# A change to a kernel

A Trainium2 kernel in raw Bass. Each change is traced through the code before it is run; then its result is given, and at the end why.

## The inputs

From the reference program:

~~~python
kernel_name = 'mk_gnn_preln_d2_gnn_r64_2385e5'
~~~

The reference program's inputs, by name, type and shape:

~~~text
x: float32 [50000, 96]
src: int32 [12500]
dst: int32 [12500]
edge_attr_96: float32 [12500, 96]
L0_gnn_W_self: float32 [96, 96]
L0_gnn_W_neigh: float32 [96, 96]
L0_gnn_b: float32 [96]
L1_gnn_W_edge: float32 [96, 96]
L1_gnn_b_edge: float32 [96]
L1_gnn_eps: float32 []
L1_gnn_W1: float32 [96, 96]
L1_gnn_b1: float32 [96]
L1_gnn_W2: float32 [96, 96]
L1_gnn_b2: float32 [96]
~~~

## The kernel

This version passes the check below. Parts that the changes do not touch are left out, as marked.

~~~python
from collections import Counter
from contextlib import ExitStack, contextmanager
import numpy as np
import concourse.bass as bass
from concourse import mybir
N_NODES = 50000
N_EDGES = 12500
H = 96
LN_EPS = 1e-5
P = 128
LAST_ACT = range(5)
RING = 4
ACT_TILES = ((), (), (0, 1), (2, 3), (4, 5), (6, 7))
OWN_TILES = (8, 9)
HALF = 5
UNIT = 2 * HALF
COLS = HALF * P
K1 = H + 1
PAIRS = -(-N_NODES // (UNIT * P))
ROWS = N_NODES // (P * UNIT) * UNIT
SLOTS = -(-N_EDGES // (UNIT * P)) * UNIT * P
ETILES = SLOTS // P
EUNITS = ETILES // UNIT
CHUNKS = 2 * EUNITS
FULL_ROWS = N_EDGES // P
REST = N_EDGES - FULL_ROWS * P
MAP_ROWS = 80
BIG = 1 << 17
f32, bf16, i32 = mybir.dt.float32, mybir.dt.bfloat16, mybir.dt.int32
ALU = mybir.AluOpType
ACT = mybir.ActivationFunctionType
class Tally:
    def __init__(self):
        self.base, self.now, self.per, self.i = Counter(), Counter(), {}, None
    def at(self, name, k=1):
        fixed = self.base[name] + self.now[name] + k
        if self.i is None or not self.per.get(name):
            return fixed
        return self.i * self.per[name] + fixed
    def take(self, name, n=1):
        value = self.at(name)
        self.now[name] += n
        return value
    @contextmanager
    def loop(self, engine, times, per):
        self.base.update(self.now)
        self.now.clear()
        with engine.Fori(0, times) as i:
            self.i, self.per = i, per
            yield i
            for name, n in self.now.items():
                assert n == per.get(name, 0), (name, n, per.get(name))
        self.i, self.per = None, {}
        self.now.clear()
        for name, n in per.items():
            self.base[name] += n * times
LN_TICKS = 12
RSQRT_MAGIC = float(0x5F1FFFF9 - (1 << 22) - (1 << 30))
RSQRT_K, RSQRT_C = 0.703952253, 0.703952253 * 2.38924456
N1_LAST = 2 * PAIRS
F2_LAST = 2 * PAIRS
SIDES = 2 * EUNITS
def build(nc, x, src, dst, edge_attr, w_self, w_neigh, b_self, w_edge, b_edge, eps, w1, b1, w2, b2, out):
    slot_of_node = nc.dram_tensor("slot_of_node", (N_NODES, 1), i32, kind="Internal").ap()
    x_slots = nc.dram_tensor("x_slots", (2 * EUNITS, P, UNIT * H), f32, kind="Internal").ap()
    table = [nc.dram_tensor(f"neigh_table{l}", (SLOTS, H), f32, kind="Internal").ap() for l in range(3)]
    edge_rows = nc.dram_tensor("edge_rows", (SLOTS, H), f32, kind="Internal").ap()
    cont_rows = nc.dram_tensor("cont_rows", (SLOTS,), bf16, kind="Internal").ap()
    with ExitStack() as ctx:
        def sb(name, shape, dt=f32):
            return ctx.enter_context(nc.sbuf_tensor(name, shape, dt))
        def sem(name):
            return ctx.enter_context(nc.semaphore(name))
        ident = sb("ident", [P, P])
        w_raw = sb("w_raw", [H, 5, H])
        WS = sb("WS", [K1, K1])
        WN = sb("WN", [K1, K1])
        WE = sb("WE", [K1, H])
        W1 = sb("W1", [K1, H])
        W1S = sb("W1S", [K1, H])
        W2 = sb("W2", [K1, H])
# ... lines 82 to 93 left out
        R = sb("R", [P, RING, UNIT, H])
        z1 = sb("z1", [P, UNIT, K1])
        z2 = sb("z2", [P, UNIT, K1])
# ... lines 97 to 100 left out
        gb = sb("gb", [K1, COLS])
        state = sb("state", [K1, 2 * SLOTS])
        same = sb("same", [K1, SLOTS], bf16)
        xg = sb("xg", [P, 2, UNIT, H])
        G = sb("G", [P, 2, HALF, H])
        T = sb("T", [P, 2, HALF, H])
        S = sb("S", [K1, 2, COLS])
# ... lines 108 to 115 left out
        F = {f"F{k}": ctx.enter_context(nc.psum_tensor(f"F{k}", [P, 1024], f32)) for k in range(3)}
        Nb = {f"N{k}": ctx.enter_context(nc.psum_tensor(f"N{k}", [P, 512], f32)) for k in range(2)}
        full = {k: sem(f"{k}_full") for k in (*F, *Nb)}
        done = {k: sem(f"{k}_done") for k in (*F, *Nb)}
        z_full = {k: sem(f"{k}_full") for k in ("z1", "z2")}
        z2_act = sem("z2_act")
        shift_ready = sem("shift_ready")
        ln_tick = sem("ln_tick")
        x_in = [sem(f"x_in{b}") for b in range(RING)]
# ... lines 125 to 136 left out
        scanned = sem("scanned")
        deg_done = sem("deg_done")
        t_full = sem("t_full")
        t_out = [sem(f"t_out{u}") for u in range(2)]
# ... lines 141 to 160 left out
        def node_rows(t, pair):
            own = t[0:P * ROWS, :].rearrange("(p r) f -> p r f", p=P)
            return own[:, bass.ds(pair * UNIT, UNIT), :]
        def last_rows(t):
            return t[N_NODES - P * UNIT:N_NODES, :].rearrange("(p r) f -> p r f", p=P)
        def slot_rows(t, chunk):
            return t[bass.ds(chunk * COLS, COLS), :].rearrange("(t p) f -> p t f", p=P)
        block = ctx.enter_context(nc.Block())
        @block.sync
        def _(sp):
# ... lines 171 to 183 left out
            for q in range(1, RING):
                sp.dma_start(R[:, q], node_rows(x, q)).then_inc(x_in[q], 16)
            sp.wait_ge(consts_dve, 3)
            for m, b in ((WS, b_self), (WE, b_edge), (W1, b1), (W1S, b1), (W2, b2)):
# ... lines 188 to 198 left out
            sp.dma_start(same[:, 1:SLOTS], cont_rows[0:SLOTS - 1].rearrange("(a e) -> a e", a=1)
                         .broadcast_to([K1, SLOTS - 1])).then_inc(same_ready, 16)
            def nodes(i, k, load=True, sage=True, last=False, slots=False):
                if load:
                    sp.wait_ge(y_out[k], 16 * (i + 1))
                    rows = last_rows(x) if last else node_rows(x, 4 * i + 4 + k)
                    sp.dma_start(R[:, k], rows).then_inc(x_in[k], 16)
                t.take("N1", int(sage))
                sp.wait_ge(done["N1"], t.take("N1") + 1)
                b = (k + 1) % RING
                if last and not load:
                    for j in range(RING):
                        sp.wait_ge(y_out[j], 16 * (PAIRS // RING - (j == b)))
                rows = last_rows(out) if last and not load else node_rows(out, 4 * i + 1 + k)
                sp.dma_start(rows, R[:, b]).then_inc(y_out[b], 16)
                if slots:
                    u = k % 2
                    sp.wait_ge(xg_in[u], 16 * UNIT * (2 * i + k // 2 + 1))
                    sp.dma_start(x_slots[bass.ds(4 * i + k, 1), :, :].rearrange("a p c -> (a p) c"),
                                 xg[:, u].rearrange("p t f -> p (t f)")).then_inc(xg_out[u], 16)
            t.take("N1")
            nodes(-1, 3, load=False)
            TURNS = PAIRS // RING - 1
            with t.loop(sp, SIDES // RING, {"N1": 8}) as i:
                for k in range(RING):
                    nodes(i, k, slots=True)
            with t.loop(sp, TURNS - 1 - SIDES // RING, {"N1": 8}) as i:
                for k in range(RING):
                    nodes(i + SIDES // RING, k)
            for k in range(RING):
                nodes(TURNS - 1, k, last=k == RING - 1)
            nodes(TURNS, 0, load=False)
            nodes(TURNS, 1, load=False)
            nodes(TURNS, 2, load=False, sage=False, last=True)
            for l in range(3):
                with t.loop(sp, EUNITS, {"T": 2}) as i:
                    for u in range(2):
                        sp.wait_ge(t_full, t.take("T"))
                        sp.dma_start(slot_rows(table[l], 2 * i + u), T[:, u]).then_inc(t_out[u], 16)
            sp.wait_ge(t_out[0], 16 * 3 * EUNITS)
            sp.wait_ge(t_out[1], 16 * 3 * EUNITS)
            sp.wait_ge(xg_out[0], 16 * EUNITS)
            sp.wait_ge(xg_out[1], 16 * EUNITS)
            sp.wait_ge(edges_copied, 32)
            def last_loads(turn, u, n1=None):
                if n1 is not None:
                    sp.wait_ge(done["N1"], n1)
                for k, j in ((0, turn), (1, turn + EUNITS)):
                    sp.dma_start(xg[:, u, k * HALF:(k + 1) * HALF, :].rearrange("p t f -> p (t f)"),
                                 x_slots[bass.ds(j, 1), :, u * HALF * H:(u + 1) * HALF * H]
                                 .rearrange("a p c -> (a p) c")).then_inc(e_in[u], 16)
                sp.dma_start(T[:, u], slot_rows(table[2], 2 * turn + u)).then_inc(e_in[u], 16)
                if n1 is not None:
                    sp.wait_ge(full["F2"], F2_LAST + 1 + 2 * (2 * turn + u - 2))
                sp.dma_start(er[:, u], slot_rows(edge_rows, 2 * turn + u)).then_inc(e_in[u], 16)
            last_loads(0, 0)
            last_loads(0, 1)
# ... lines 256 to 263 left out
        def _(pool):
# ... lines 265 to 272 left out
            pool.wait_ge(consts_pool, 4)
            def order():
                pool.sem_inc(pool_order, 1)
            def copy_indices(to, of):
                pool.tensor_copy(to, of).then_inc(idx_copied, 1)
                pool.wait_ge(idx_copied, t.take("copy"))
                order()
            def map_unit(unit, u, first):
                if not first:
                    pool.wait_ge(map_in[u], 16 * UNIT * t.at("map", 0))
# ... lines 283 to 289 left out
            def map_lookup(unit, u):
                copy_indices(iring[:, u], x_idx[:, bass.ds(unit * UNIT, UNIT)])
                for k in range(UNIT):
                    pool.indirect_dma_start(
                        out=qring[:, u, k:k + 1], out_offset=None, in_=slot_of_node,
                        in_offset=bass.IndirectOffsetOnAxis(ap=iring[:, u, k:k + 1], axis=0),
                        bounds_check=N_NODES - 1, oob_is_err=False).then_inc(q_in[u], 16)
# ... lines 297 to 337 left out
            def neighbours(l, c, u, use):
                pool.wait_ge(g_zero[u], use)
                order()
                copy_indices(iring[:, u, 0:HALF], q_idx[:, bass.ds(c * HALF, HALF)])
                for k in range(HALF):
                    pool.indirect_dma_start(
                        out=G[:, u, k, :], out_offset=None, in_=table[l],
                        in_offset=bass.IndirectOffsetOnAxis(ap=iring[:, u, k:k + 1], axis=0),
                        bounds_check=SLOTS - 1, oob_is_err=False).then_inc(g_in[u], 16)
# ... lines 347 to 372 left out
            def gather(c, use):
                neighbours(2, c, use[1], 2 * EUNITS + use[0] + 1)
# ... lines 375 to 388 left out
        def _(pe):
            t = Tally()
            def claim(name):
                pe.wait_ge(done[name], t.at(name))
            def fill(name, last):
                last.then_inc(full[name], 1)
                t.take(name)
            def transposes(name, z):
                for k in range(HALF):
                    last = nc.tensor.transpose(F[name][0:z.shape[2], k * P:(k + 1) * P], z[:, k, :], ident[:])
                fill(name, last)
            def wide(name, w, h, rows, more=()):
                for lo, n in ((0, 512), (512, COLS - 512)):
                    tiles = [k for k in range(HALF) if lo <= k * P < lo + n] if more else []
                    last = nc.tensor.matmul(F[name][0:rows, lo:lo + n], w, h[:, lo:lo + n] if not callable(h)
                                            else h(lo, n), start=True, stop=True)
                    for k in tiles:
                        last = nc.tensor.matmul(F[name][0:H, k * P:(k + 1) * P], more[k], ident[:],
                                                start=False, stop=True, skip_group_check=True)
                fill(name, last)
            def tall(name, h, w, width, rows=None):
                if rows is not None:
                    nc.tensor.matmul(Nb[name][:, 0:HALF * width], ident[:], rows.rearrange("p t f -> p (t f)"),
                                     start=True, stop=True)
                for k in range(HALF):
                    last = nc.tensor.matmul(Nb[name][:, k * width:(k + 1) * width], h[:, k * P:(k + 1) * P], w,
                                            start=rows is None, stop=True, skip_group_check=rows is not None)
                fill(name, last)
            pe.wait_ge(consts_pool, 3)
            pe.wait_ge(loaded_w, 16 * 5)
            claim("F0")
            for n in range(5):
                last = nc.tensor.transpose(F["F0"][0:H, n * H:(n + 1) * H], w_raw[:, n, :],
                                           ident[0:H, 0:H])
            fill("F0", last)
            pe.wait_ge(rows_ready, 1)
            claim("N0")
            for k in range(3):
                last = nc.tensor.transpose(Nb["N0"][:, k * ETILES:(k + 1) * ETILES], rows_f[:, k, :],
                                           ident[0:ETILES, 0:ETILES])
            fill("N0", last)
            pe.wait_ge(weights_sb, 1)
            pe.wait_ge(loaded_b, 16 * 6)
            pe.wait_ge(consts_dve, 3)
            def nodes(first, second, slots=False):
                if first:
                    pe.wait_ge(z_full["z1"], t.take("z1"))
                    claim("F0")
                    transposes("F0", z1[:, 0:HALF, :])
                    claim("F1")
                    transposes("F1", z1[:, HALF:UNIT, :])
                    for _ in range(2):
                        claim("F0")
                        wide("F0", WS[:], ha, K1)
                        claim("F1")
                        wide("F1", WS[:], hb, K1)
                    claim("F0")
                    claim("N0")
                    tall("N0", ha, WS[:, 0:H], H)
                if second:
                    pe.wait_ge(z2_act, t.at("z2"))
                    pe.wait_ge(z_full["z2"], t.at("z2"))
                    t.take("z2")
                    claim("F2")
                    transposes("F2", z2[:, 0:HALF, :])
                claim("F1")
                if first:
                    claim("N1")
                    tall("N1", hb, WS[:, 0:H], H)
                if second:
                    transposes("F1", z2[:, HALF:UNIT, :])
                    claim("F2")
                    wide("F2", W1S[:], ga, H)
                    if slots:
                        pe.wait_ge(zg_full, t.take("zg"))
                        transposes("F0", zx[:, 0:HALF, :])
                    claim("F1")
                    wide("F1", W1S[:], gb, H)
                    claim("F2")
                    claim("N0")
                    tall("N0", ga, W2[:], H)
                    if slots:
                        claim("F0")
                        transposes("F0", zx[:, HALF:UNIT, :])
                    claim("F1")
                    claim("N1")
                    tall("N1", gb, W2[:], H)
            nodes(True, False)
            nodes(True, True)
            nodes(True, True)
            per = {"F0": 6, "F1": 10, "F2": 4, "N0": 4, "N1": 4, "z1": 2, "z2": 2}
            with t.loop(pe, SIDES // 2, {**per, "F0": 10, "zg": 2}):
                nodes(True, True, slots=True)
                nodes(True, True, slots=True)
            with t.loop(pe, (PAIRS - SIDES - 4) // 2, per):
                nodes(True, True)
                nodes(True, True)
            nodes(True, True)
            nodes(False, True)
            def columns(side, c):
                return lambda lo, n: state[:, bass.ds(side * SLOTS + c * COLS + lo, n)]
            def layer_step(l, turn, u, a, b, f):
                c = 2 * turn + u
                if a and l:
                    pe.wait_ge(g_in[u], 16 * HALF * (EUNITS * (l - 1) + turn + 1))
                    claim("F0")
                    wide("F0", WS[:], columns(0, c), K1, [G[:, u, k, :] for k in range(HALF)])
                if b:
                    pe.wait_ge(scanned, t.take("scan"))
                    claim("N0")
                    tall("N0", S[:, 1 - u], WN[:], K1)
                if f:
                    t_use = t.take("T")
                    if l < 2:
                        pe.wait_ge(t_full, t_use)
                        claim("F1")
                        wide("F1", WS[:], columns(1, c - 2), K1, [T[:, u, k, :] for k in range(HALF)])
            pe.wait_ge(done["F0"], t.at("F0", 0) + 1)
            for l in range(3):
                layer_step(l, 0, 0, True, False, False)
                layer_step(l, 0, 1, True, True, False)
                with t.loop(pe, EUNITS - 1, {"F0": 2 * (l > 0), "N0": 2, "F1": 2 * (l < 2), "scan": 2,
                                             "T": 2}) as i:
                    for u in range(2):
                        layer_step(l, i + 1, u, True, True, True)
                layer_step(l, EUNITS, 0, False, True, True)
                layer_step(l, EUNITS, 1, False, False, True)
            def last_step(turn, k, a, b, c):
                u, q, use = k % 2, 4 * turn + k, 2 * turn + k // 2
                if a:
                    pe.wait_ge(state_copied, t.take("hc"))
                    pe.wait_ge(g_in[u], 16 * HALF * (2 * EUNITS + use + 1))
                    claim("N0")
                    tall("N0", ha, WS[:, 0:H], H, G[:, u])
                    pe.wait_ge(e_in[u], 16 * 4 * (use + 1))
                    claim("N1")
                    tall("N1", hb, WS[:, 0:H], H, T[:, u])
                if c:
                    pe.wait_ge(h_mixed, t.take("mix"))
                    claim("F1")
                    wide("F1", W1[:], columns(1, q - 2), H)
                if b:
                    pe.wait_ge(z2_act, t.take("z2"))
                    pe.wait_ge(z_full["z2"], t.at("z2", 0))
                    claim("F0")
                    transposes("F0", z2[:, 0:HALF, :])
                    claim("F1")
                    transposes("F1", z2[:, HALF:UNIT, :])
                    claim("F2")
                    pe.wait_ge(done["F0"], t.at("F0"))
                    h = columns(0, q - 1)
                    for lo, n in ((0, 512), (512, COLS - 512)):
                        nc.tensor.matmul(F["F2"][0:H, lo:lo + n], WE[:], ga[:, lo:lo + n], start=True, stop=False)
                        last = nc.tensor.matmul(F["F2"][0:H, lo:lo + n], ident[0:K1, 0:H], h(lo, n),
                                                start=False, stop=True)
                    fill("F2", last)
                if c:
                    if not b:
                        claim("F1")
                    claim("N1")
                    tall("N1", gb, W2[:], H)
                if a:
                    claim("F2")
                    transposes("F2", er[:, u])
            for k in range(RING):
                last_step(0, k, True, k > 0, k > 1)
            with t.loop(pe, CHUNKS // RING - 1, {"F0": 4, "F1": 8, "F2": 8, "N0": 4, "N1": 8, "z2": 4, "hc": 4,
# ... lines 556 to 561 left out
        def _(act):
            t = Tally()
            for name in F:
                act.sem_inc(done[name], 1)
            def drain(name, to, rows, relu=True, order=False):
                act.wait_ge(full[name], t.take(name))
                if order:
                    act.sem_inc(act_order, 1)
                nc.scalar.activation(to, F[name][0:rows, 0:COLS], ACT.Relu if relu else ACT.Copy)\
                    .then_inc(done[name], 1)
            act.wait_ge(full["F0"], t.take("F0"))
            act.wait_ge(consts_dve, 3)
            for n, (m, w) in enumerate(((WS, 0), (WN, 1), (WE, 2), (W1, 3), (W2, 4))):
                last = nc.scalar.activation(m[0:H, 0:H], F["F0"][0:H, w * H:(w + 1) * H], ACT.Copy)
            last = nc.scalar.activation(W1S[0:H, :], F["F0"][0:H, 3 * H:4 * H], ACT.Copy)
            last.then_inc(done["F0"], 1)
            def normalise(rows, tiles):
                for k in tiles:
                    last = nc.scalar.activation(z2[:, k, 0:H], rows[:, k, :], ACT.Identity,
                                                bias=shift[:, k:k + 1], scale=rstd[:, k:k + 1])
                return last
            def nodes(b, first, second, slots=None):
                for n, tiles in enumerate(ACT_TILES):
                    if first:
                        name, to = (("F0", ha), ("F1", hb))[n % 2]
                        drain(name, to[:], K1)
                    if second and tiles:
                        if not any(ACT_TILES[:n]):
                            act.wait_ge(shift_ready, t.take("shift"))
                        last = normalise(R[:, b], tiles)
                        if not any(ACT_TILES[n + 1:]):
                            last.then_inc(z2_act, 1)
                if second:
                    drain("F2", ga[:], K1)
                    drain("F1", gb[:], K1)
                    drain("F2", ga[0:H, :], H)
                    if slots is not None:
                        drain("F0", state[:, bass.ds(slots * 2 * COLS, COLS)], K1, order=True)
                    drain("F1", gb[0:H, :], H)
                    if slots is not None:
                        drain("F0", state[:, bass.ds(slots * 2 * COLS + COLS, COLS)], K1, order=True)
            nodes(3, True, False)
            nodes(0, True, True)
            nodes(1, True, True)
            per = {"F0": 3 * RING, "F1": 5 * RING, "F2": 2 * RING, "shift": RING}
            with t.loop(act, SIDES // RING, {**per, "F0": 5 * RING}) as i:
                for k in range(RING):
                    nodes((2 + k) % RING, True, True, slots=4 * i + k)
            with t.loop(act, (PAIRS - SIDES - 4) // RING, per):
                for k in range(RING):
                    nodes((2 + k) % RING, True, True)
            nodes(2, True, True)
            nodes(3, False, True)
            def layer_step(l, c, a, f):
                if a and l:
                    drain("F0", state[:, bass.ds(c * COLS, COLS)], K1, order=True)
                if f and l < 2:
                    drain("F1", state[:, bass.ds(SLOTS + (c - 2) * COLS, COLS)], K1, order=True)
            for l in range(3):
                layer_step(l, 0, True, False)
                layer_step(l, 1, True, False)
                with t.loop(act, EUNITS - 1, {"F0": 2 * (l > 0), "F1": 2 * (l < 2)}) as i:
                    for u in range(2):
                        layer_step(l, 2 * i + 2 + u, True, True)
                layer_step(l, CHUNKS, False, True)
                layer_step(l, CHUNKS + 1, False, True)
            act.wait_ge(done["F0"], t.at("F0", 0) + 1)
            act.wait_ge(done["F1"], t.at("F1", 0) + 1)
            def copy_states(q):
                nc.scalar.activation(ha[:], state[:, bass.ds(q * COLS, COLS)], ACT.Copy)
                nc.scalar.activation(hb[:], state[:, bass.ds(SLOTS + q * COLS, COLS)], ACT.Copy)\
                    .then_inc(state_copied, 1)
            def last_step(turn, k, a, b, c, more=True):
                q = 4 * turn + k
                if c:
                    drain("F1", gb[0:H, :], H)
                if b:
                    drain("F0", state[:, bass.ds((q - 1) * COLS, COLS)], K1, order=True)
                    drain("F1", state[:, bass.ds(SLOTS + (q - 1) * COLS, COLS)], K1, order=True)
                    drain("F2", state[0:H, bass.ds((q - 1) * COLS, COLS)], H, order=True)
                if a:
                    act.wait_ge(full["N1"], t.take("N1", 1 + c))
                    act.sem_inc(act_order, 1)
                    if more:
                        copy_states(q + 1)
                    act.wait_ge(shift_ready, t.take("shift"))
                    normalise(R[:, k], LAST_ACT).then_inc(z2_act, 1)
                    drain("F2", ga[0:H, :], H, relu=False)
            copy_states(0)
            t.base["N1"] = N1_LAST
            for k in range(RING):
                last_step(0, k, True, k > 0, k > 1)
# ... lines 654 to 661 left out
        def _(dve):
# ... lines 663 to 704 left out
            dve.sem_inc(done["N0"], 1)
            def tick(last):
                last.then_inc(ln_tick, 1)
                dve.wait_ge(ln_tick, t.take("ln"))
            def statistics(rows, col):
                for k in range(UNIT):
                    last = nc.vector.bn_stats(st[:, col + k, :], rows[:, k, :])
                return last
            def moments(c):
                nc.vector.tensor_tensor(mean[:, c], st[:, c, 1], st[:, c, 4], ALU.add)
                nc.vector.tensor_tensor(diff[:, c], st[:, c, 1], st[:, c, 4], ALU.subtract)
                tick(nc.vector.scalar_tensor_tensor(out=var[:, c], in0=st[:, c, 2], scalar=H * LN_EPS,
                                                    in1=st[:, c, 5], op0=ALU.add, op1=ALU.add))
                nc.vector.tensor_scalar(mean[:, c], mean[:, c], 0.5, None, ALU.mult)
                tick(nc.vector.scalar_tensor_tensor(out=diff[:, c], in0=diff[:, c], scalar=-0.125, in1=diff[:, c],
                                                    op0=ALU.mult, op1=ALU.mult))
                tick(nc.vector.scalar_tensor_tensor(out=var[:, c], in0=var[:, c], scalar=-0.5 / H,
                                                    in1=diff[:, c], op0=ALU.mult, op1=ALU.add))
                tick(nc.vector.tensor_scalar(rstd[:, c].bitcast(i32), var[:, c].bitcast(i32), -0.5, RSQRT_MAGIC,
                                             ALU.mult, ALU.add))
                tick(nc.vector.scalar_tensor_tensor(out=diff[:, c], in0=var[:, c], scalar=3.0 * RSQRT_K,
                                                    in1=rstd[:, c], op0=ALU.mult, op1=ALU.mult))
                tick(nc.vector.tensor_tensor(diff[:, c], diff[:, c], rstd[:, c], ALU.mult))
                tick(nc.vector.scalar_tensor_tensor(out=rstd[:, c], in0=diff[:, c], scalar=1.5 * RSQRT_C,
                                                    in1=rstd[:, c], op0=ALU.add, op1=ALU.mult))
                tick(nc.vector.scalar_tensor_tensor(out=diff[:, c], in0=var[:, c], scalar=1.0 / 2.25,
                                                    in1=rstd[:, c], op0=ALU.mult, op1=ALU.mult))
                tick(nc.vector.tensor_tensor(diff[:, c], diff[:, c], rstd[:, c], ALU.mult))
                tick(nc.vector.scalar_tensor_tensor(out=diff[:, c], in0=diff[:, c], scalar=5.0 / 3.0,
                                                    in1=diff[:, c], op0=ALU.add, op1=ALU.mult))
                tick(nc.vector.scalar_tensor_tensor(out=rstd[:, c], in0=diff[:, c], scalar=1.25,
                                                    in1=rstd[:, c], op0=ALU.add, op1=ALU.mult))
            def normalise(rows, z, col, tiles=range(UNIT)):
                for k in tiles:
                    last = nc.vector.tensor_scalar(z[:, k, 0:H], rows[:, k, :], mean[:, col + k:col + k + 1],
                                                   rstd[:, col + k:col + k + 1], ALU.subtract, ALU.mult)
                return last
            def layernorm(rows, z):
                tick(statistics(rows, UNIT))
                moments(slice(UNIT, 2 * UNIT))
                return normalise(rows, z, UNIT)
            def add_rows(name, to, rows):
                dve.wait_ge(full[name], t.take(name))
                nc.vector.tensor_tensor(to, rows, Nb[name][:, 0:HALF * H].rearrange("p (t f) -> p t f", f=H),
                                        ALU.add).then_inc(done[name], 1)
            lo, hi = slice(0, HALF), slice(HALF, UNIT)
            def nodes(i, k, first=True, second=True, ahead=True, slots=False, slots_before=True):
                t.take("F1", 3 * first + 2 * second)
                t.take("F0", 3 * first + 2 * (slots and slots_before))
                mine, before = R[:, (k + 2) % RING], R[:, (k + 1) % RING]
                if first:
                    add_rows("N0", mine[:, lo], mine[:, lo])
                    add_rows("N1", mine[:, hi], mine[:, hi])
                    dve.wait_ge(done["N1"], t.at("N1", 0) + 1)
                    last = statistics(mine, 0)
                    if ahead:
                        dve.wait_ge(x_in[k], 16 * (i + 2))
                        last = statistics(R[:, k], UNIT)
                    if slots:
                        dve.wait_ge(xg_in[k % 2], 16 * UNIT * (2 * i + k // 2 + 1))
                        last = statistics(xg[:, k % 2], 2 * UNIT)
                    tick(last)
                    if second:
                        dve.wait_ge(z2_act, t.take("z2_act"))
                    moments(slice(0, (1 + ahead + slots) * UNIT))
                    nc.vector.scalar_tensor_tensor(out=shift[:], in0=mean[:, 0:UNIT], scalar=-1.0,
                                                   in1=rstd[:, 0:UNIT], op0=ALU.mult, op1=ALU.mult)\
                        .then_inc(shift_ready, 1)
                if second:
                    add_rows("N0", before[:, lo], before[:, lo])
                    add_rows("N1", before[:, hi], before[:, hi])
                if first:
                    if second:
                        dve.wait_ge(full["F1"], t.at("F1", -1))
                    normalise(mine, z2, 0, OWN_TILES).then_inc(z_full["z2"], 1)
                if ahead:
                    dve.wait_ge(full["F1"], t.at("F1"))
                    normalise(R[:, k], z1, UNIT).then_inc(z_full["z1"], 1)
                if slots:
                    if slots_before:
                        dve.wait_ge(full["F0"], t.at("F0", 0))
                    normalise(xg[:, k % 2], zx, 2 * UNIT).then_inc(zg_full, 1)
            t.take("F0")
            for q in range(2):
                dve.wait_ge(x_in[q], 16)
                if q:
                    dve.wait_ge(full["F1"], t.at("F1"))
                layernorm(R[:, q], z1).then_inc(z_full["z1"], 1)
            nodes(-1, 2, second=False)
            nodes(-1, 3)
            turns, with_slots = PAIRS // RING - 1, SIDES // RING
            for k in range(RING):
                nodes(0, k, slots=True, slots_before=k > 0)
            per = {"F1": 5 * RING, "F0": 3 * RING, "N0": 2 * RING, "N1": 2 * RING, "ln": RING * LN_TICKS,
                   "z2_act": RING}
            with t.loop(dve, with_slots - 1, {**per, "F0": 5 * RING}) as i:
                for k in range(RING):
                    nodes(i + 1, k, slots=True)
            t.take("F0", 2)
            with t.loop(dve, turns - with_slots, per) as i:
                for k in range(RING):
                    nodes(i + with_slots, k)
            nodes(turns, 0, ahead=False)
            nodes(turns, 1, ahead=False)
            nodes(turns, 2, first=False, ahead=False)
            t.take("F2", 2 * PAIRS)
            def scan(c, u, data):
                if not (isinstance(c, int) and c == 0):
                    dve.wait_ge(scanned, t.at("scan", 0))
                nc.vector.tensor_tensor_scan(S[:, u], same[:, bass.ds(c * COLS, COLS)], data,
                                             S[:, 1 - u, COLS - 1:COLS], ALU.mult, ALU.add)\
                    .then_inc(scanned, 1)
                t.take("scan")
            dve.wait_ge(same_ready, 16)
            dve.wait_ge(done["F0"], t.at("F0", 0) + 1)
            def layer_step(l, turn, u, a, b, f, reused=True):
                c = 2 * turn + u
                if a:
                    if l:
                        dve.wait_ge(full["F0"], t.at("F0"))
                        nc.vector.memset(G[:, u], 0.0).then_inc(g_zero[u], 1)
                        dve.wait_ge(done["F0"], t.take("F0") + 1)
                    scan(c, u, state[:, bass.ds(c * COLS, COLS)])
                if b:
                    dve.wait_ge(full["N0"], t.take("N0"))
                    sums = Nb["N0"][:, 0:HALF * K1].rearrange("p (t f) -> p t f", f=K1)
                    degrees = rdeg[:, bass.ds((c - 1) * HALF, HALF)]
                    if l == 0:
                        nc.vector.reciprocal(degrees, sums[:, :, H]).then_inc(deg_done, 1)
                        dve.wait_ge(deg_done, t.take("deg"))
                    if reused:
                        dve.wait_ge(t_out[1 - u], 16 * (l * EUNITS + turn - 1 + u))
                        dve.wait_ge(full["F1"], t.at("F1", 0))
                    nc.vector.tensor_tensor(T[:, 1 - u], sums[:, :, 0:H],
                                            degrees.unsqueeze(2).broadcast_to([P, HALF, H]),
                                            ALU.mult).then_inc(t_full, 1)
                    dve.wait_ge(t_full, t.take("T"))
                    dve.sem_inc(done["N0"], 1)
                if f:
                    t.take("F1", int(l < 2))
            for l in range(3):
                layer_step(l, 0, 0, True, False, False)
                layer_step(l, 0, 1, True, True, False, reused=l > 0)
                start = 1
                if l == 0:
                    layer_step(l, 1, 0, True, True, True, reused=False)
                    layer_step(l, 1, 1, True, True, True)
                    start = 2
                with t.loop(dve, EUNITS - start, {"scan": 2, "N0": 2, "T": 2, "deg": 2 * (l == 0),
                                                  "F1": 2 * (l < 2), "F0": 2 * (l > 0)}) as i:
                    for u in range(2):
                        layer_step(l, i + start, u, True, True, True)
                layer_step(l, EUNITS, 0, False, True, True)
                layer_step(l, EUNITS, 1, False, False, True)
            for b in range(RING):
                dve.wait_ge(y_out[b], 16 * (PAIRS // RING))
            def last_step(turn, k, a, b, c, reused=True):
                u, q, use = k % 2, 4 * turn + k, 2 * turn + k // 2
                if a:
                    dve.wait_ge(e_in[u], 16 * 4 * (use + 1))
                    if reused:
                        dve.wait_ge(yo[u], 16 * HALF * (use - 1))
                    add_rows("N0", R[:, k, lo], xg[:, u, lo])
                    add_rows("N1", R[:, k, hi], xg[:, u, hi])
                    nc.vector.memset(G[:, u], 0.0).then_inc(g_zero[u], 1)
                    dve.wait_ge(done["N1"], t.at("N1", 0) + 1)
                    tick(statistics(R[:, k], 0))
                    dve.wait_ge(z2_act, t.take("z2_act"))
                    moments(slice(0, UNIT))
                    nc.vector.scalar_tensor_tensor(out=shift[:], in0=mean[:, 0:UNIT], scalar=-1.0,
                                                   in1=rstd[:, 0:UNIT], op0=ALU.mult, op1=ALU.mult)\
                        .then_inc(shift_ready, 1)
                if c:
                    t.take("F1")
                if b:
                    dve.wait_ge(done["F2"], t.take("F2") + 1)
                    dve.wait_ge(scanned, t.at("scan", 0))
                    nc.vector.tensor_tensor_scan(S[0:H, 1 - u], same[0:H, bass.ds((q - 1) * COLS, COLS)],
                                                 state[0:H, bass.ds((q - 1) * COLS, COLS)],
                                                 S[0:H, u, COLS - 1:COLS],
                                                 ALU.mult, ALU.add).then_inc(scanned, 1)
                    dve.wait_ge(scanned, t.take("scan"))
                    dve.wait_ge(done["F1"], t.take("F1") + 1)
                    h = state[0:H, bass.ds(SLOTS + (q - 1) * COLS, COLS)]
                    nc.vector.scalar_tensor_tensor(out=h, in0=h, scalar=eps1[0:H, :], in1=S[0:H, 1 - u],
                                                   op0=ALU.mult, op1=ALU.add).then_inc(h_mixed, 1)
                if a:
                    t.take("F2")
                    own = [k for k in range(UNIT) if k not in LAST_ACT]
                    normalise(R[:, k], z2, 0, own).then_inc(z_full["z2"], 1)
                if c:
                    r = R[:, (k - 2) % RING, hi]
                    add_rows("N1", r, r)
            for k in range(RING):
                last_step(0, k, True, k > 0, k > 1, reused=False)
            with t.loop(dve, CHUNKS // RING - 1, {"N0": 4, "N1": 8, "ln": 4 * LN_TICKS, "F2": 8, "F1": 8,
                                                  "scan": 4, "z2_act": 4}) as i:
                for k in range(RING):
                    last_step(i + 1, k, True, True, True)
            last_step(CHUNKS // RING, 0, False, True, True)
            last_step(CHUNKS // RING, 1, False, False, True)
_INS = ["x", "src", "dst", "edge_attr_96", "L0_gnn_W_self", "L0_gnn_W_neigh", "L0_gnn_b", "L1_gnn_W_edge",
        "L1_gnn_b_edge", "L1_gnn_eps", "L1_gnn_W1", "L1_gnn_b1", "L1_gnn_W2", "L1_gnn_b2"]
def kernel(**inputs):
# ... lines 909 to 912 left out
    for name in _INS:
# ... lines 914 to 917 left out
        args.append(nc.dram_tensor("in_" + name, a.shape, mybir.dt.from_np(a.dtype), kind="ExternalInput").ap())
    out = nc.dram_tensor("out", (N_NODES, H), f32, kind="ExternalOutput").ap()
# ... lines 920 to 923 left out
~~~

## The check

Each version is built for the chip and then run in the instruction-level simulator with its race detector on. The run must end, and the outputs must be finite and agree with the reference within bounds. A version can fail by a data race, a semaphore race, a deadlock, NaN or inf, wrong values, a read of memory that it has not written, or a refusal by the build. The simulator fills memory that was never written with NaN and refuses most reads of bytes that still belong to an earlier tile.

## Change 1, to the kernel above

~~~diff
--- before.py
+++ after.py
@@ -59,6 +59,7 @@
 RSQRT_K, RSQRT_C = 0.703952253, 0.703952253 * 2.38924456
 N1_LAST = 2 * PAIRS
 F2_LAST = 2 * PAIRS
+LATE = 8
 SIDES = 2 * EUNITS
 def build(nc, x, src, dst, edge_attr, w_self, w_neigh, b_self, w_edge, b_edge, eps, w1, b1, w2, b2, out):
     slot_of_node = nc.dram_tensor("slot_of_node", (N_NODES, 1), i32, kind="Internal").ap()
@@ -218,23 +219,39 @@
                                  xg[:, u].rearrange("p t f -> p (t f)")).then_inc(xg_out[u], 16)
             t.take("N1")
             nodes(-1, 3, load=False)
-            TURNS = PAIRS // RING - 1
             with t.loop(sp, SIDES // RING, {"N1": 8}) as i:
                 for k in range(RING):
                     nodes(i, k, slots=True)
-            with t.loop(sp, TURNS - 1 - SIDES // RING, {"N1": 8}) as i:
+            def step(q, **more):
+                nodes((q - 2) // RING, (q - 2) % RING, **more)
+            for q in range(SIDES + 2, PAIRS - 2 * LATE):
+                step(q)
+            def store(l, chunk, u):
+                sp.wait_ge(t_full, t.take("T"))
+                sp.dma_start(slot_rows(table[l], chunk), T[:, u]).then_inc(t_out[u], 16)
+            def turn_stores(l, turn):
+                store(l, 2 * turn - 1, 1)
+                store(l, 2 * turn, 0)
+            store(0, 0, 0)
+            with t.loop(sp, EUNITS - 1, {"T": 2}) as i:
+                turn_stores(0, i + 1)
+            store(0, CHUNKS - 1, 1)
+            store(1, 0, 0)
+            q = PAIRS - 2 * LATE
+            with t.loop(sp, LATE // RING, {"T": 2 * RING, "N1": 2 * RING}) as i:
                 for k in range(RING):
-                    nodes(i + SIDES // RING, k)
-            for k in range(RING):
-                nodes(TURNS - 1, k, last=k == RING - 1)
-            nodes(TURNS, 0, load=False)
-            nodes(TURNS, 1, load=False)
-            nodes(TURNS, 2, load=False, sage=False, last=True)
-            for l in range(3):
-                with t.loop(sp, EUNITS, {"T": 2}) as i:
-                    for u in range(2):
-                        sp.wait_ge(t_full, t.take("T"))
-                        sp.dma_start(slot_rows(table[l], 2 * i + u), T[:, u]).then_inc(t_out[u], 16)
+                    turn_stores(1, 4 * i + 1 + k)
+                    nodes(i + (q - 2 + k) // RING, (q - 2 + k) % RING)
+            turn_stores(1, EUNITS - 1)
+            store(1, CHUNKS - 1, 1)
+            store(2, 0, 0)
+            for turn in range(1, 1 + LATE):
+                turn_stores(2, turn)
+                q = PAIRS - 1 - LATE + turn
+                step(q, load=q < PAIRS - 2, last=q == PAIRS - 3)
+            turn_stores(2, EUNITS - 1)
+            store(2, CHUNKS - 1, 1)
+            step(PAIRS, load=False, sage=False, last=True)
             sp.wait_ge(t_out[0], 16 * 3 * EUNITS)
             sp.wait_ge(t_out[1], 16 * 3 * EUNITS)
             sp.wait_ge(xg_out[0], 16 * EUNITS)
@@ -445,17 +462,15 @@
                     claim("F0")
                     claim("N0")
                     tall("N0", ha, WS[:, 0:H], H)
-                if second:
-                    pe.wait_ge(z2_act, t.at("z2"))
-                    pe.wait_ge(z_full["z2"], t.at("z2"))
-                    t.take("z2")
-                    claim("F2")
-                    transposes("F2", z2[:, 0:HALF, :])
                 claim("F1")
                 if first:
                     claim("N1")
                     tall("N1", hb, WS[:, 0:H], H)
                 if second:
+                    pe.wait_ge(z2_act, t.take("z2"))
+                    pe.wait_ge(z_full["z2"], t.at("z2", 0))
+                    claim("F2")
+                    transposes("F2", z2[:, 0:HALF, :])
                     transposes("F1", z2[:, HALF:UNIT, :])
                     claim("F2")
                     wide("F2", W1S[:], ga, H)
@@ -480,11 +495,8 @@
             with t.loop(pe, SIDES // 2, {**per, "F0": 10, "zg": 2}):
                 nodes(True, True, slots=True)
                 nodes(True, True, slots=True)
-            with t.loop(pe, (PAIRS - SIDES - 4) // 2, per):
+            for q in range(SIDES + 3, PAIRS - 2 * LATE):
                 nodes(True, True)
-                nodes(True, True)
-            nodes(True, True)
-            nodes(False, True)
             def columns(side, c):
                 return lambda lo, n: state[:, bass.ds(side * SLOTS + c * COLS + lo, n)]
             def layer_step(l, turn, u, a, b, f):
@@ -507,12 +519,20 @@
             for l in range(3):
                 layer_step(l, 0, 0, True, False, False)
                 layer_step(l, 0, 1, True, True, False)
-                with t.loop(pe, EUNITS - 1, {"F0": 2 * (l > 0), "N0": 2, "F1": 2 * (l < 2), "scan": 2,
-                                             "T": 2}) as i:
+                late = LATE if l else 0
+                layer = {"F0": 2 * (l > 0), "N0": 2, "F1": 2 * (l < 2), "scan": 2, "T": 2}
+                if l:
+                    both = {name: layer.get(name, 0) + per.get(name, 0) // 2 for name in {**per, **layer}}
+                    with t.loop(pe, late, both) as i:
+                        for u in range(2):
+                            layer_step(l, i + 1, u, True, True, True)
+                        nodes(True, True)
+                with t.loop(pe, EUNITS - 1 - late, layer) as i:
                     for u in range(2):
-                        layer_step(l, i + 1, u, True, True, True)
+                        layer_step(l, i + 1 + late, u, True, True, True)
                 layer_step(l, EUNITS, 0, False, True, True)
                 layer_step(l, EUNITS, 1, False, False, True)
+            nodes(False, True)
             def last_step(turn, k, a, b, c):
                 u, q, use = k % 2, 4 * turn + k, 2 * turn + k // 2
                 if a:
@@ -534,6 +554,12 @@
                     transposes("F0", z2[:, 0:HALF, :])
                     claim("F1")
                     transposes("F1", z2[:, HALF:UNIT, :])
+                if c:
+                    if not b:
+                        claim("F1")
+                    claim("N1")
+                    tall("N1", gb, W2[:], H)
+                if b:
                     claim("F2")
                     pe.wait_ge(done["F0"], t.at("F0"))
                     h = columns(0, q - 1)
@@ -542,11 +568,6 @@
                         last = nc.tensor.matmul(F["F2"][0:H, lo:lo + n], ident[0:K1, 0:H], h(lo, n),
                                                 start=False, stop=True)
                     fill("F2", last)
-                if c:
-                    if not b:
-                        claim("F1")
-                    claim("N1")
-                    tall("N1", gb, W2[:], H)
                 if a:
                     claim("F2")
                     transposes("F2", er[:, u])
@@ -607,11 +628,8 @@
             with t.loop(act, SIDES // RING, {**per, "F0": 5 * RING}) as i:
                 for k in range(RING):
                     nodes((2 + k) % RING, True, True, slots=4 * i + k)
-            with t.loop(act, (PAIRS - SIDES - 4) // RING, per):
-                for k in range(RING):
-                    nodes((2 + k) % RING, True, True)
-            nodes(2, True, True)
-            nodes(3, False, True)
+            for q in range(SIDES + 3, PAIRS - 2 * LATE):
+                nodes((q - 1) % RING, True, True)
             def layer_step(l, c, a, f):
                 if a and l:
                     drain("F0", state[:, bass.ds(c * COLS, COLS)], K1, order=True)
@@ -620,11 +638,21 @@
             for l in range(3):
                 layer_step(l, 0, True, False)
                 layer_step(l, 1, True, False)
-                with t.loop(act, EUNITS - 1, {"F0": 2 * (l > 0), "F1": 2 * (l < 2)}) as i:
+                late = LATE if l else 0
+                layer = {"F0": 2 * (l > 0), "F1": 2 * (l < 2)}
+                if l:
+                    both = {name: RING * layer.get(name, 0) + per[name] for name in per}
+                    with t.loop(act, late // RING, both) as i:
+                        for k in range(RING):
+                            for u in range(2):
+                                layer_step(l, 8 * i + (2 + 2 * k + u), True, True)
+                            nodes((PAIRS - 2 * LATE - 1 + k) % RING, True, True)
+                with t.loop(act, EUNITS - 1 - late, layer) as i:
                     for u in range(2):
-                        layer_step(l, 2 * i + 2 + u, True, True)
+                        layer_step(l, 2 * i + (2 * late + 2 + u), True, True)
                 layer_step(l, CHUNKS, False, True)
                 layer_step(l, CHUNKS + 1, False, True)
+            nodes((PAIRS - 1) % RING, False, True)
             act.wait_ge(done["F0"], t.at("F0", 0) + 1)
             act.wait_ge(done["F1"], t.at("F1", 0) + 1)
             def copy_states(q):
@@ -638,12 +666,14 @@
                 if b:
                     drain("F0", state[:, bass.ds((q - 1) * COLS, COLS)], K1, order=True)
                     drain("F1", state[:, bass.ds(SLOTS + (q - 1) * COLS, COLS)], K1, order=True)
-                    drain("F2", state[0:H, bass.ds((q - 1) * COLS, COLS)], H, order=True)
                 if a:
                     act.wait_ge(full["N1"], t.take("N1", 1 + c))
                     act.sem_inc(act_order, 1)
                     if more:
                         copy_states(q + 1)
+                if b:
+                    drain("F2", state[0:H, bass.ds((q - 1) * COLS, COLS)], H, order=True)
+                if a:
                     act.wait_ge(shift_ready, t.take("shift"))
                     normalise(R[:, k], LAST_ACT).then_inc(z2_act, 1)
                     drain("F2", ga[0:H, :], H, relu=False)
@@ -748,7 +778,11 @@
                 nc.vector.tensor_tensor(to, rows, Nb[name][:, 0:HALF * H].rearrange("p (t f) -> p t f", f=H),
                                         ALU.add).then_inc(done[name], 1)
             lo, hi = slice(0, HALF), slice(HALF, UNIT)
-            def nodes(i, k, first=True, second=True, ahead=True, slots=False, slots_before=True):
+            def nodes(i, k, first=True, second=True, ahead=True, slots=False, slots_before=True,
+                      after=True):
+                if after:
+                    dve.wait_ge(full["F1"], t.at("F1"))
+                    normalise(R[:, (k + 3) % RING], z1, UNIT).then_inc(z_full["z1"], 1)
                 t.take("F1", 3 * first + 2 * second)
                 t.take("F0", 3 * first + 2 * (slots and slots_before))
                 mine, before = R[:, (k + 2) % RING], R[:, (k + 1) % RING]
@@ -777,22 +811,19 @@
                     if second:
                         dve.wait_ge(full["F1"], t.at("F1", -1))
                     normalise(mine, z2, 0, OWN_TILES).then_inc(z_full["z2"], 1)
-                if ahead:
-                    dve.wait_ge(full["F1"], t.at("F1"))
-                    normalise(R[:, k], z1, UNIT).then_inc(z_full["z1"], 1)
                 if slots:
                     if slots_before:
                         dve.wait_ge(full["F0"], t.at("F0", 0))
                     normalise(xg[:, k % 2], zx, 2 * UNIT).then_inc(zg_full, 1)
             t.take("F0")
-            for q in range(2):
-                dve.wait_ge(x_in[q], 16)
-                if q:
-                    dve.wait_ge(full["F1"], t.at("F1"))
-                layernorm(R[:, q], z1).then_inc(z_full["z1"], 1)
+            dve.wait_ge(x_in[0], 16)
+            layernorm(R[:, 0], z1).then_inc(z_full["z1"], 1)
+            dve.wait_ge(x_in[1], 16)
+            tick(statistics(R[:, 1], UNIT))
+            moments(slice(UNIT, 2 * UNIT))
             nodes(-1, 2, second=False)
             nodes(-1, 3)
-            turns, with_slots = PAIRS // RING - 1, SIDES // RING
+            with_slots = SIDES // RING
             for k in range(RING):
                 nodes(0, k, slots=True, slots_before=k > 0)
             per = {"F1": 5 * RING, "F0": 3 * RING, "N0": 2 * RING, "N1": 2 * RING, "ln": RING * LN_TICKS,
@@ -801,13 +832,10 @@
                 for k in range(RING):
                     nodes(i + 1, k, slots=True)
             t.take("F0", 2)
-            with t.loop(dve, turns - with_slots, per) as i:
-                for k in range(RING):
-                    nodes(i + with_slots, k)
-            nodes(turns, 0, ahead=False)
-            nodes(turns, 1, ahead=False)
-            nodes(turns, 2, first=False, ahead=False)
-            t.take("F2", 2 * PAIRS)
+            def step(q, **more):
+                nodes((q - 2) // RING, (q - 2) % RING, **more)
+            for q in range(SIDES + 2, PAIRS - 2 * LATE):
+                step(q)
             def scan(c, u, data):
                 if not (isinstance(c, int) and c == 0):
                     dve.wait_ge(scanned, t.at("scan", 0))
@@ -850,12 +878,29 @@
                     layer_step(l, 1, 0, True, True, True, reused=False)
                     layer_step(l, 1, 1, True, True, True)
                     start = 2
-                with t.loop(dve, EUNITS - start, {"scan": 2, "N0": 2, "T": 2, "deg": 2 * (l == 0),
-                                                  "F1": 2 * (l < 2), "F0": 2 * (l > 0)}) as i:
+                layer = {"scan": 2, "N0": 2, "T": 2, "deg": 2 * (l == 0), "F1": 2 * (l < 2), "F0": 2 * (l > 0)}
+                q = PAIRS - 2 * LATE
+                if l == 1:
+                    with t.loop(dve, LATE // RING, {name: RING * layer.get(name, 0) + per.get(name, 0)
+                                                    for name in {**per, **layer}}) as i:
+                        for k in range(RING):
+                            for u in range(2):
+                                layer_step(l, 4 * i + (1 + k), u, True, True, True)
+                            nodes(i + (q - 2 + k) // RING, (q - 2 + k) % RING)
+                    start += LATE
+                if l == 2:
+                    for turn in range(1, 1 + LATE):
+                        for u in range(2):
+                            layer_step(l, turn, u, True, True, True)
+                        q = PAIRS - 1 - LATE + turn
+                        step(q, ahead=q < PAIRS - 2, after=q < PAIRS - 1)
+                    start += LATE
+                with t.loop(dve, EUNITS - start, layer) as i:
                     for u in range(2):
                         layer_step(l, i + start, u, True, True, True)
                 layer_step(l, EUNITS, 0, False, True, True)
                 layer_step(l, EUNITS, 1, False, False, True)
+            step(PAIRS, first=False, ahead=False, after=False)
             for b in range(RING):
                 dve.wait_ge(y_out[b], 16 * (PAIRS // RING))
             def last_step(turn, k, a, b, c, reused=True):
@@ -876,6 +921,8 @@
                         .then_inc(shift_ready, 1)
                 if c:
                     t.take("F1")
+                    r = R[:, (k - 2) % RING, hi]
+                    add_rows("N1", r, r)
                 if b:
                     dve.wait_ge(done["F2"], t.take("F2") + 1)
                     dve.wait_ge(scanned, t.at("scan", 0))
@@ -892,9 +939,6 @@
                     t.take("F2")
                     own = [k for k in range(UNIT) if k not in LAST_ACT]
                     normalise(R[:, k], z2, 0, own).then_inc(z_full["z2"], 1)
-                if c:
-                    r = R[:, (k - 2) % RING, hi]
-                    add_rows("N1", r, r)
             for k in range(RING):
                 last_step(0, k, True, k > 0, k > 1, reused=False)
             with t.loop(dve, CHUNKS // RING - 1, {"N0": 4, "N1": 8, "ln": 4 * LN_TICKS, "F2": 8, "F1": 8,
~~~

### Trace

1. The diff, in order.
 - Constants: `LATE = 8` is added. PAIRS = 40, SIDES = 20, EUNITS = 10, CHUNKS = 20, SLOTS = 12800, RING = 4.
 - SP: the node steps q = 24..39 move among the stores of `table[1]` and `table[2]`, and the last one, q = 40, behind them. Touches R, T, `x_in`, `y_out`, `t_full`, `t_out`, `done["N1"]`.
 - PE `nodes`: the z2 low-half transposes into F2 move behind `tall("N1", hb, ...)`.
 - PE main: one node call remains before the layers, and 8 go into each of layers 1 and 2. `nodes(False, True)` follows the layers.
 - PE `last_step`: `tall("N1", gb, ...)` moves in front of the F2 fill.
 - ACT: the same interleave. In `last_step` the F2 drain into `state` moves behind the N1 wait and `copy_states`.
 - DVE `nodes`: the z1 normalise moves from the end of one step to the start of the next (`after`).
 - DVE main: the prologue is split, the node loop is unrolled and interleaved, and `t.take("F2", 2 * PAIRS)` is among the removed lines.
 - DVE `last_step`: the second N1 add moves in front of block b.

2. Does SP still cover every pair? The slots loop runs q = 2..21, then `step` gives 22 and 23. The layer 1 loop starts at q = 24 with (22+k)//4 = 5, 5, 6, 6 and (22+k)%4 = 2, 3, 0, 1, so two trips give 24..31. Layer 2 has q = 31 + turn = 32..39. `step(PAIRS, ...)` gives 40. `last=q == PAIRS - 3` is q = 37, which loads pair 39. Stores are of pair q-1, so 38 goes out at q = 39 and 39 at q = 40. Covered.

3. Do the T stores match the order in which DVE fills T? DVE fills chunk 0 at (turn 0, u 1), then chunks 2·turn-1 and 2·turn in each turn, and chunk 19 at turn 10. SP issues `store(l, 0, 0)`, then `turn_stores` for turns 1..9, then `store(l, CHUNKS - 1, 1)`: 20 per layer. In layer 1, SP waits for two stores and then does node 23 + turn. DVE does the two layer steps and then that node. No crossed wait.

4. Do the node counts agree on the engines? PE does pairs 0, 1, 2, then 3..22, then 23, then 24..31 and 32..39, then the tail. ACT's slot for pair 24 is (40-16-1)%4 = 3 = (24-1)%4, and the same for pair 32. DVE steps are 0..23, 24..31, 32..39, 40. The PE loop budget `both` for layer 1 gives F0 2+3, F1 2+5, N0 2+2. ACT gives F0 8+12 and F1 8+20 over four turns. DVE gives F0 20, F1 28, N0 16, scan 8, T 8. Each matches what one body takes, so the `Tally` assertion holds.

5. Is z1 overwritten too early after the move? At q = 0 DVE waits `full["F1"]` ≥ 1, the high-half transpose of pair 0, and then writes pair 1. At q = 1 the count is 3, so the wait is 4, the transpose of pair 1. In layer 1 both engines count two F1 uses before the node. PE matmuls complete in program order, so the low half is finished as well. z1 gets one write in the prologue and one at each of q = 0..38, which makes 40.
 The mean and rstd columns 10..19 are read at the start of a step, before that step's `moments` rewrites them, and the preceding ticks order their production. Closed.

6. Can the z2 move in PE `nodes` cross a wait? ACT drains F0 and F1 three times each and normalises z2 between those drains, then drains F2, F1, F2, F1. PE fills in that order. `t.take("z2")` followed by `t.at("z2", 0)` names the same value twice. DVE's own-tile write waits for `full["F1"]` at N-1, the z2 high-half transpose, which on PE comes after the low half. Closed.

7. Do interleaved layers disturb G, T or S? `dve.wait_ge(full["F0"], t.at("F0"))` still names this chunk's wide, since both sides count three F0 uses per node. T reuse waits `t.at("F1", 0)`, which now includes the node's five F1 fills. PE issues those before the next layer step, and they need only DVE work that is already past. S is protected by the previous step's `full["N0"]`. Closed. The pool's remaining code is left out and is unchanged.

8. `last_step`, order on PE, ACT and DVE. PE at turn 0, k = 2: tall N0, tall N1 (hb), wide F1, z2 transposes F0 and F1, tall N1 (gb), F2 fill, er transposes. ACT drains F1 to gb, F0 and F1 to state, waits for the first N1, copies states, drains F2 to state, normalises, and drains F2 to ga. DVE adds N0 and N1, computes moments, adds the second N1, then runs block b. The second tall needs the hb add, which DVE does first. No cycle.

9. What counts F2 on DVE? The only takes visible are in `last_step`: `dve.wait_ge(done["F2"], t.take("F2") + 1)` in b and `t.take("F2")` in a. The node steps take F1 and F0, never F2. The old code made up for this with `t.take("F2", 2 * PAIRS)`, that is 80. The new text has no replacement: after `step(PAIRS, first=False, ...)` come the `y_out` waits and then `last_step`.
 ACT starts `done["F2"]` at 1, and PE fills F2 twice in each of 40 second halves, so it stands at 81 before the final phase.
 At k = 0 DVE takes 1 for the er transposes. At k = 1 `take` returns 2, so the wait is for 3. The required drain is the 82nd fill, whose value is 83. The wait for 3 was already met during the node phase. In later trips the count rises by two per step, as `done["F2"]` does, so the deficit stays 80. The largest value asked in this phase is about 41, below 81, so every one of these waits is vacuous.

10. Does another wait order the scan behind the drain? ACT's drain is `drain("F2", state[0:H, bass.ds((q - 1) * COLS, COLS)], H, order=True)`. DVE's scan reads `state[0:H, bass.ds((q - 1) * COLS, COLS)]`, the same bytes.
 At k = 1:
 - `z2_act`: DVE took 39 in the nodes (q = 1..39), takes 40 at k = 0 and 41 at k = 1. The 41st increment is ACT's normalise of k = 0, which comes before ACT's drain of k = 1.
 - `full["N0"]`, `full["N1"]`, `done["N1"]`: PE fills these before the F2 fill, and DVE drains them itself.
 - `scanned` is DVE's own semaphore.
 - `done["F1"]` is waited for after the scan, and ACT drains F1 before F2 in any case.
 - The added N1 at c is filled by PE before the F2 fill, and it is absent at k = 1.
 Nothing orders them. The Trainium skill's architecture page says engines run in parallel and synchronise only through semaphores, so a DVE read and an ACT write of one SBUF range are concurrent here. ACT's F2 drain also now sits behind `copy_states`, so it is later than before, and the scan would usually read h without the edge term.

11. Other final-phase counts: `N1_LAST` = 80 still equals 2·40, and SP's `F2_LAST + 1` wait uses the constant and stays right. Only DVE's F2 count is lost.

12. Weighing: the interleave holds in count and order. The removed 80 leaves the scan's guard met long in advance, which is an unordered read against write of `state` on every schedule. Wrong sums would follow, but the race detector is expected to meet it first. Forecast: a data race between ACT's F2 drain and DVE's scan at turn 0, k = 1.

Verdict before the run: it fails with a data race (chance of passing: 4 in 100).

### Result

The version failed with a data race.

~~~text
RaceCondition: Single-core race (core 0)
READ(state) without proper synchronization with prior op WRITE(state) which is Activation instruction #857, but this READ is only synchronized with Activation instructions through #855.
Prior Instruction I-5103 : ACT Activation out=[dt.float32@state_set:[[25600, 97], [1, 640]]] in=[dt.float32@F0_set:[[1024, 97], [1, 640]], 0, 1, 0] func=ActivationFunctionType.Relu  update:S[F0_done]++1
Current Instruction I-8702 : DVE TensorScalarPtr wait:S[scanned]>=60 out=[dt.float32@S_set:[[1280, 96], [1, 640]]] in=[dt.bfloat16@same_set:[[12800, 96], [1, 640]], dt.float32@S_set+1279:[[1280, 96], [1, 1]], dt.float32@state_set:[[25600, 96], [1, 640]]] op0=AluOpType.mult reverse0=False op1=AluOpType.add reverse1=False apply_transpose=False is_tensor_scalar_addr=False is_scalar_tensor_tensor=True is_tensor_tensor_scan=True negate_second_output=False  update:S[scanned]++1
~~~

## Trying a fix

Steps 9 and 10 found this: the guard lost its 80 uses. I-8702 is DVE's scan at k = 1; the prior write it misses is ACT #857, I-5103, the F0 drain into the same `state` columns, ahead of the F2 drain. The repair restores `2 * PAIRS` F2 uses.

~~~diff
--- before.py
+++ after.py
@@ -902,4 +902,5 @@
                 layer_step(l, EUNITS, 1, False, False, True)
             step(PAIRS, first=False, ahead=False, after=False)
+            t.take("F2", 2 * PAIRS)
             for b in range(RING):
                 dve.wait_ge(y_out[b], 16 * (PAIRS // RING))
~~~

At k = 1 the wait becomes `done["F2"]` ≥ 83, the drain of the 82nd fill; it follows ACT's F0 drain too, so both writes precede the scan. No cycle arises: that drain needs only the first N1 fill and `copy_states`, and PE's second `tall` precedes the F2 fill. The take lies outside every loop, so no budget moves. What remains is a fault in later steps of the final phase, which the first stop hid; their printed counts agree. Chance of passing: 88 in 100.

The patched version passed the check.

The run confirms that the restored 80 closes the race and that no other fault stops this version in the simulator; it was not run on a chip. The patch cures the fault and keeps the whole interleave, giving up nothing of the change. The forecast's "needs only the first N1 fill and `copy_states`" is false: `drain` first executes `act.wait_ge(full[name], t.take(name))`, so ACT needs the F2 fill as well.

## Why change 1 failed

A wait orders one access after another only if its value cannot be reached before that other access has finished. The rule comes from the code's arithmetic and the message.

Before the change, `t.take("F2", 2 * PAIRS)` carried the node phase's fills into DVE's count, so the wait for the F2 drain also covered the F0 drain: PE executes `pe.wait_ge(done["F0"], t.at("F0"))` before it fills F2, so the F2 drain comes after the F0 drain has finished.

The Trainium skill's architecture page says that engines synchronise only through semaphores, so a chip could read stale `state` too (not run).

The trace in hindsight. Step 9 decided it: 3 asked where 83 was needed, with the counter already at 81.

Step 12 forecast another write than the message reports: "a data race between ACT's F2 drain and DVE's scan". The reported write is ACT's F0 drain into the same `state` columns, also unordered. The F2 drain stays equally unguarded in the failing version, but the message does not name it. The place, turn 0 and k = 1, was forecast rightly.

The result bears out step 10's finding that no other wait orders the scan. That the scan "would usually read h without the edge term" is a guess, not run; an older state is possible too. Step 7 left the pool's unseen lines aside.

The patched version shows that the interleaving itself passes the simulator.

To carry over. When a change moves or deletes a phase, check each hand-kept semaphore count that the phase's end adjusted, here a bulk `t.take`. A wait that asks for too small a value does not order the access it was meant to guard.
